# A change to a kernel

A Trainium2 kernel in raw Bass. Each change is traced through the code before it is run; then its result is given, and at the end why.

## The inputs

From the reference program:

~~~python
kernel_name = 'mk_flamingo_gated_d2_seqx_r8_3fdc34'
~~~

The reference program's inputs, by name, type and shape:

~~~text
x: float32 [4, 256, 256]
itok_BxS_13_99985: int32 [4, 256]
ctx_2048: float32 [4, 256, 256]
mask_BxSxS2_ff0: float32 [4, 256, 256]
g_xattn: float32 [2]
g_ffn: float32 [2]
L0_ffn_w_gate: float32 [1024, 256]
L0_ffn_w_up: float32 [1024, 256]
L0_ffn_w_down: float32 [256, 1024]
L1_xattn_wq: float32 [256, 256]
L1_xattn_bq: float32 [256]
L1_xattn_wk: float32 [256, 256]
L1_xattn_bk: float32 [256]
L1_xattn_wv: float32 [256, 256]
L1_xattn_bv: float32 [256]
L1_xattn_wo: float32 [256, 256]
L1_xattn_bo: float32 [256]
L1_ffn_positions: int32 [2, 128]
L1_ffn_ln1_w: float32 [256]
L1_ffn_ln2_w: float32 [256]
L1_ffn_q_w: float32 [3072, 256]
L1_ffn_kv_w: float32 [4160, 256]
L1_ffn_o_w: float32 [256, 2048]
L1_ffn_gate_w: float32 [16, 256]
L1_ffn_w1: float32 [16, 352, 256]
L1_ffn_w2: float32 [16, 256, 176]
L1_ffn_sh_gu_w: float32 [704, 256]
L1_ffn_sh_down_w: float32 [256, 352]
~~~

## The kernel

This version passes the check below. Parts that the changes do not touch are left out, as marked.

~~~python
import concourse.bass as bass
from concourse import mybir
from contextlib import ExitStack
P = 128
B, S, D = 4, 256, 256
T = B * S // P
TB = S // P
C = D // P
E0 = 4
VOCAB = 12500
F0 = 1024
FC = F0 // P
XH, XD = 16, 16
XG = 4
XA = XG * XD + XG
NH, HD, QHD = 16, 128, 192
E1, TOPK, I1 = 16, 4, 176
SHI = 2 * I1
ROUTED = E1 * I1 // P
CH = -(-(E1 * I1 + SHI) // P)
LAST = E1 * I1 + SHI - (CH - 1) * P
WCH = 4 * P + D
# ... lines 23 to 29 stand in the diff
def flamingo(nc, x, itok, ctxT, mask, gates, w_gate, w_up, w_down, wq, wkT, wvT, wo, bq, bkc, bv, bo,
             ln1c, ln2c, qwT, kwT, vwT, owT, gate_wT, w_moe, ident_d, tri_d, headmask_d, sel_d, out):
    f32, bf16, fp16 = mybir.dt.float32, mybir.dt.bfloat16, mybir.dt.float16
    ALU, ACT, AX = mybir.AluOpType, mybir.ActivationFunctionType, mybir.AxisListType
    ctx = ExitStack()
    with ctx:
        def sb(name, shape, dt=f32):
            return ctx.enter_context(nc.sbuf_tensor(name, shape, dt))
        def sem(name):
            return ctx.enter_context(nc.semaphore(name))
        xs = sb("xs", [P, T, D])
        ctxT_sb = sb("ctxT_sb", [P, C, B * S])
        hid = sb("hid", [P, T, D])
# ... lines 43 to 48 stand in the diff
        zbuf, ubuf, gubuf = (temps[:, 256 * i:256 * i + 256] for i in range(3))
# ... lines 50 to 55 left out
        oq = temps[:, 4608:4736].bitcast(bf16)
# ... lines 57 to 89 stand in the diff
        actE = armW[:, 1024:2048].bitcast(fp16).rearrange("p (r k n) -> p r k n", r=2, k=2)
        ident = sb("ident", [P, P])
# ... lines 92 to 97 stand in the diff
        hT = sb("hT", [P, C, P])
        qb = sb("qb", [P, 2, D], bf16)
# ... lines 100 to 106 stand in the diff
        tok_i = sb("tok_i", [P, T], mybir.dt.int32)
        tok = sb("tok", [P, T])
# ... lines 109 to 139 left out
        rdC = sb("rdC", [P, XH])
        mxD, nmD, rsD, riD = (sb(n, [P, 2, 2]) for n in ("mxD", "nmD", "rsD", "riD"))
        lg = sb("lg", [P, 2, 8, E1])
        lw = sb("lw", [P, 2, 3 * E1], bf16)
        wqo = hid[:, 0:4, :].rearrange("p (k c) n -> p k c n", k=2)
        diag = hid[:, 4:6, :].rearrange("p a (i n) -> p (a i) n", i=2)
        bank = [ctx.enter_context(nc.psum_tensor(f"bank{i}", [P, 512], f32)) for i in range(8)]
        def halfs(i):
            return bank[i][:, :].bitcast(bf16)
        names = ("x0 x1 tok gates ctx wkv consts raw biases wqo cols tri ln gw sel qw kw vw ow").split()
        ld = {n: sem("ld_" + n) for n in names}
        ld_mask = [sem(f"ld_mask{i}") for i in range(2)]
        ld_moe = [sem(f"ld_moe{i}") for i in range(len(LOADS))]
        st_out = sem("st_out")
        vec_step, pow_in, pow_out = sem("vec_step"), sem("pow_in"), sem("pow_out")
        (identb_ready, tg_ready, ones_ready, vaug_zero, kproj, kraw_ready, keysm_ready, vproj, v_ready, wabs_ready,
         wsum_ready, ternary_ready, xwb_ready, xwT_psum, xwT_ready, diag_ready, swb_psum, swb_ready) = (
            sem(n) for n in ("identb_ready tg_ready ones_ready vaug_zero kproj kraw_ready keysm_ready vproj v_ready "
# ... lines 158 to 163 left out
        (c_xq, c_xqTp, c_xqTs, c_qp, c_q, c_qTp, c_qTs, c_s, c_sm, c_nm, c_p, c_pTp, c_pTs, c_pv, c_pvs, c_oT, c_o,
         c_oqTp, c_oqTs, c_op, c_x3) = (
            sem("c_" + n) for n in "xq xqTp xqTs qp q qTp qTs s sm nm p pTp pTs pv pvs oT o oqTp oqTs op x3".split())
        (d_h, d_xn, d_vo, d_vofree, d_qkp, d_qs, d_s, d_sm, d_nm, d_e, d_p, d_pTp, d_pTs, d_a, d_as) = (
            sem("d_" + n) for n in "h xn vo vofree qkp qs s sm nm e p pTp pTs a as".split())
# ... lines 169 to 175 stand in the diff
            b, h = divmod(i, NH)
# ... lines 177 to 196 stand in the diff
        def misc_plan():
# ... lines 198 to 206 left out
        FRONT = T + 5
# ... lines 208 to 212 left out
        def _(sp):
# ... lines 214 to 220 left out
            sp.dma_start(tri[:, :], tri_d).then_inc(ld["tri"], 16)
            for i in range(2):
                sp.dma_start(maskt[:, i, :], mask[i]).then_inc(ld_mask[i], 16)
            for t in range(2, T):
# ... lines 225 to 240 stand in the diff
                sp.dma_start(armR[:, place[lo]:place[lo] + WCH * (hi - lo)],
                             w_moe[:, WCH * lo:WCH * hi]).then_inc(ld_moe[k], 16)
            for t in range(T):
                sp.wait_ge(e_out, t + 1)
# ... lines 245 to 273 left out
        def _(dve):
            steps = [0]
            def run(ins):
                steps[0] += 1
                ins.then_inc(vec_step, 1)
            def settle():
                dve.wait_ge(vec_step, steps[0])
            def step(ins):
                run(ins)
                settle()
# ... lines 284 to 355 left out
            def zsel(t):
                dve.wait_ge(a_z, 2 * t + 2)
                step(V.tensor_scalar(zbuf, bank[0][:, 0:D], em[:, 0, t:t + 1], None, ALU.mult))
                for e in range(1, E0):
                    ins = V.scalar_tensor_tensor(zbuf, bank[e // 2][:, D * (e % 2):D * (e % 2) + D],
# ... lines 361 to 368 left out
            def x1(t):
                dve.wait_ge(a_y, t + 1)
                for e in range(E0):
                    ins = V.scalar_tensor_tensor(xs[:, t, :], bank[e // 2][:, D * (e % 2):D * (e % 2) + D],
# ... lines 373 to 460 left out
            def c_back(t):
                dve.wait_ge(c_op, t + 1)
                step(V.scalar_tensor_tensor(obuf, bank[misc_bank("op", t)][:, 0:D], cc[:, t, 5:6],
                                            swb[:, 2:4, :].rearrange("p a n -> p (a n)"), ALU.mult, ALU.mult))
# ... lines 465 to 472 stand in the diff
                    if t < 2:
                        dve.wait_ge(a_hTp, T)
                        dve.wait_ge(b_xqTp, T)
                    else:
                        dve.wait_ge(d_vo, VO["T", (t - 2) // 2, t % 2] + 1)
                    step(V.tensor_tensor_reduce(out=hbuf[:, t % 2, :], in0=hid[:, t, :], in1=hid[:, t, :],
                                                scale=1.0 / D, scalar=0.0, op0=ALU.mult, op1=ALU.add,
                                                accum_out=mv[:, j + 1, 1:2]))
                    V.tensor_scalar(powin[:, j + 1:j + 2], mv[:, j + 1, 1:2], 1e-6, None,
                                    ALU.add).then_inc(pow_in, 1)
                    dve.wait_ge(pow_out, j + 2)
                    V.tensor_scalar(hbuf[:, t % 2, :], hid[:, t, :], rstd[:, j + 1:j + 2], None,
                                    ALU.mult).then_inc(d_xn, 1)
# ... lines 486 to 492 stand in the diff
                if kind in "TX":
                    if n == 0:
                        dve.wait_ge(ld["ln"], 32)
                    w = ln1_sb if kind == "T" else ln2_sb
# ... lines 497 to 512 stand in the diff
                    step(V.tensor_reduce(L[:, 0, 8:9], bank[p][:, 0:E1], AX.X, ALU.max, negate=True))
                    V.tensor_scalar(L[:, 1, :], bank[p][:, 0:E1], L[:, 0, 8:9], None, ALU.add).then_inc(d_vofree, 1)
                else:
                    dve.wait_ge(e_w, t + 1)
# ... lines 517 to 522 stand in the diff
                if a:
# ... lines 524 to 572 left out
                if i == 0:
                    ternary(0)
                    ternary(1)
                    dve.wait_ge(ld["x1"], 16)
                if g:
                    b_quant(i - 1)
# ... lines 579 to 607 stand in the diff
                step(V.reciprocal(riD[:, r, :], rsD[:, r, :]))
# ... lines 609 to 620 stand in the diff
                step(V.tensor_tensor_reduce(out=x2buf[:, t % TB, :], in0=hid[:, t, :], in1=hid[:, t, :], scale=1.0 / D,
                                            scalar=0.0, op0=ALU.mult, op1=ALU.add, accum_out=mv[:, j, 1:2]))
                V.tensor_scalar(powin[:, j:j + 1], mv[:, j, 1:2], 1e-6, None, ALU.add).then_inc(pow_in, 1)
                dve.wait_ge(pow_out, j + 1)
                V.tensor_scalar(x2buf[:, t % TB, :], hid[:, t, :], rstd[:, j:j + 1], None, ALU.mult).then_inc(e_x2, 1)
            def e_route(t):
                r = t % 2
                L = lg[:, r, :, :]
                mx8, pr, keep, w, r1, r2 = (L[:, i, :] for i in range(6))
                dve.wait_ge(e_ex, t + 1)
                step(V.tensor_reduce(mx8[:, 9:10], pr, AX.X, ALU.add))
                step(V.reciprocal(mx8[:, 10:11], mx8[:, 9:10]))
                step(V.tensor_scalar(pr, pr, mx8[:, 10:11], None, ALU.mult))
                step(V.max(mx8[:, 0:8], pr))
                step(V.memset(mx8[:, TOPK:8], 2.0))
                step(V.match_replace(out=keep, in_to_replace=mx8[:, 0:8], in_values=pr, imm_value=-1.0))
                step(V.tensor_scalar(keep, keep, 0.0, None, ALU.is_lt))
                step(V.tensor_tensor(w, keep, pr, ALU.mult))
                step(V.tensor_reduce(mx8[:, 9:10], w, AX.X, ALU.add))
                step(V.reciprocal(mx8[:, 10:11], mx8[:, 9:10]))
                step(V.tensor_scalar(w, w, mx8[:, 10:11], None, ALU.mult))
                if t >= 2:
                    dve.wait_ge(d_vo, VO["W", t // TB - 1, r] + 1)
                step(V.tensor_copy(lw[:, r, 0:E1], w))
                step(V.tensor_tensor(r1, w, lw[:, r, 0:E1], ALU.subtract))
# ... lines 646 to 685 stand in the diff
                g = thE[0:rows, r, :]
                dve.wait_ge(e_th, n + 1)
                step(V.scalar_tensor_tensor(g, g, 1.0, bank[2 * r][0:rows, :], ALU.add, ALU.mult))
                if c < ROUTED:
# ... lines 690 to 701 stand in the diff
                dve.wait_ge(e_yt, t + 1)
                step(V.scalar_tensor_tensor(hid[:, t, :], bank[t % 2][:, 0:D], YSCALE, hid[:, t, :], ALU.mult, ALU.add))
                V.scalar_tensor_tensor(xs[:, t, :], hid[:, t, :], tg[:, 3:4], xs[:, t, :], ALU.mult,
                                       ALU.add).then_inc(e_out, 1)
        @block.scalar
        def _(act):
            A = nc.scalar
# ... lines 709 to 717 left out
            def copy(dst, src, s):
                A.copy(dst, src).then_inc(s, 1)
# ... lines 720 to 782 left out
            def keys():
                act.wait_ge(ld["cols"], 16)
                for k in range(2 * C):
                    c, half = divmod(k, 2)
                    act.wait_ge(kproj, k + 1)
                    A.activation(kraw[:, c, 512 * half:512 * half + 512], bank[6 + k % 2][:, :], ACT.Identity,
                                 bias=bk_sb[:, c:c + 1]).then_inc(kraw_ready, 1)
            def magnitudes():
                act.wait_ge(ld["raw"], 48)
                for k in range(3):
                    if k:
# ... lines 794 to 799 stand in the diff
                a, g, m, s, r, o = (0 <= i - n < T for n in range(6))
# ... lines 801 to 844 left out
                if r:
                    c_pT(i - 4, 7)
# ... lines 847 to 873 stand in the diff
                    if g >= 2:
                        act.wait_ge(d_a, g - 1)
                    copy(probDT[:, g % 2, :], bank[4][:, 0:3 * P], d_pTs)
                if 1 <= i < G + 1:
# ... lines 878 to 894 stand in the diff
                act.wait_ge(e_gu, n + 1)
                if n >= 2:
                    act.wait_ge(e_act, n - 1)
# ... lines 898 to 904 stand in the diff
# ... lines 905 to 913 left out
        def _(pe):
            M = nc.tensor.matmul
            Tr = nc.tensor.transpose
            def keys():
                pe.wait_ge(ld["wkv"], 32)
                for k in range(2 * C):
                    c, half = divmod(k, 2)
# ... lines 921 to 926 left out
            def values(t):
# ... lines 928 to 931 left out
                for i in range(C):
# ... lines 933 to 938 stand in the diff
# ... lines 939 to 1065 left out
                last.then_inc(c_op, 1)
# ... lines 1067 to 1074 stand in the diff
                else:
# ... lines 1076 to 1088 left out
                elif kind == "W":
                    pe.wait_ge(e_w, t + 1)
# ... lines 1091 to 1122 stand in the diff
            pe.wait_ge(ld["ctx"], 16)
            for i in range(FRONT):
# ... lines 1125 to 1153 left out
                if i == 0:
# ... lines 1155 to 1158 left out
                    for k in range(2):
                        for c in range(C):
                            for n in range(C):
                                at = 512 * k + D * n + P * c
# ... lines 1163 to 1166 left out
                if i == FRONT - 1:
                    for u in range(TB):
# ... lines 1169 to 1176 stand in the diff
                if o:
# ... lines 1178 to 1194 left out
                unit(6)
# ... lines 1196 to 1210 stand in the diff
# ... lines 1211 to 1213 left out
                last.then_inc(d_pTp, 1)
            def d_pv(g):
# ... lines 1216 to 1218 left out
                if g >= 1:
                    pe.wait_ge(d_as, g)
                M(bank[5][:, 0:S], vals[:, b % 2, 0, HD * h:HD * h + HD], probDT[:, g % 2, 0:S], start=True, stop=False)
                M(bank[5][:, P:S], vals[:, b % 2, 1, HD * h:HD * h + HD], probDT[:, g % 2, S:3 * P],
                  start=False, stop=True).then_inc(d_a, 1)
# ... lines 1224 to 1230 stand in the diff
                if 1 <= i < G:
# ... lines 1232 to 1238 left out
                if h == 3:
# ... lines 1240 to 1264 stand in the diff
                    pe.wait_ge(e_gud, n - 1)
                for k in range(2):
# ... lines 1267 to 1283 stand in the diff
                    pe.wait_ge(e_yT, C)
# ... lines 1285 to 1291 left out
def kernel(**inputs):
# ... lines 1293 to 1296 left out
    def tiles(a):
        a = a.reshape(-1, P, a.shape[-1])
        return np.ascontiguousarray(a.transpose(1, 0, 2))
    def rows(v):
# ... lines 1301 to 1308 stand in the diff
                   np.float32(ASCALE).view(np.uint32) >> 16, 0).astype(np.uint16)
# ... lines 1310 to 1315 left out
    moe = np.zeros((P, CH, WCH), np.float32)
# ... lines 1317 to 1319 left out
    qw = g["L1_ffn_q_w"].reshape(NH, QHD, D)[:, :HD, :].reshape(NH * HD, D)
    kv = g["L1_ffn_kv_w"]
    arrays = {
# ... lines 1323 to 1336 left out
        "bv": rows(g["L1_xattn_bv"]),
# ... lines 1338 to 1347 stand in the diff
    }
# ... lines 1349 to 1358 left out
~~~

## The check

Each version is built for the chip and then run in the instruction-level simulator with its race detector on. The run must end, and the outputs must be finite and agree with the reference within bounds. A version can fail by a data race, a semaphore race, a deadlock, NaN or inf, wrong values, a read of memory that it has not written, or a refusal by the build. The simulator fills memory that was never written with NaN and refuses most reads of bytes that still belong to an earlier tile. The race detector takes semaphore waits and drains, with what follows from them, as order. Queue order serves between TensorE's matmuls and transposes, except in the row-tile case below; on another engine it does not order a compute instruction's write after an earlier compute instruction's read, whatever the distance. It also counts as data races, when nothing orders them, two engines on one PSUM bank and 32-partition quadrant, reads included; two matmuls from different row tiles of one tiling mode into one bank and quadrant; and two Pool instructions in which different Q7 cores both read or both write the same 16 partitions, the cores being counted from each operand's start partition. A wait on an engine's compute instruction covers its earlier compute instructions. Most reads of SBUF or PSUM bytes last written under another tensor's name are refused, padding included.

## Change 1, to the kernel above

~~~diff
--- before.py
+++ after.py
@@ -23,7 +23,7 @@
 MAGIC = 12582912.0
 NEG = -3.0e38
 SCALE = float(QHD) ** -0.5
-XSCALE, WSCALE, HSCALE = 2.0 ** 6, 2.0 ** 8, 2.0 ** 2
+XSCALE, WSCALE, QSCALE, HSCALE = 2.0 ** 6, 2.0 ** 8, 2.0 ** 6, 2.0 ** 2
 ASCALE = HSCALE / (WSCALE * XSCALE) ** 2
 YSCALE = 0.5 / (HSCALE * WSCALE)
 AHEAD = 6
@@ -43,6 +43,7 @@
         armK = sb("armK", [P, 16384])
         armR = sb("armR", [P, 20992])
         armW = sb("armW", [P, 3072])
+        xw8 = sb("xw8", [P, 4 * C * D // 2])
         keysm = armK[:, 0:8192].rearrange("p (b c h s) -> p b c h s", b=2, c=C, h=8)
         kraw = armK[:, 8192:10240].rearrange("p (c n) -> p c n", c=C)
         temps = armK[:, 10240:16384]
@@ -57,33 +58,45 @@
         oqT = temps[:, 4736:4864].bitcast(bf16).rearrange("p (c n) -> p c n", c=C)
         qTC = temps[:, 4864:5376].rearrange("p (r c n) -> p r c n", r=2, c=C)
         guT = temps[:, 5376:5632].rearrange("p (c n) -> p c n", c=C)
-        kw = armK[:, 0:4096].rearrange("p (c n) -> p c n", c=C)
-        qw = armK[:, 4096:8192].rearrange("p (c n) -> p c n", c=C)
-        ow = armK[:, 8192:12288].rearrange("p (h n) -> p h n", h=NH)
-        vw = armR[:, 16896:20992].rearrange("p (c n) -> p c n", c=C)
-        sel = armK[0:3 * E1, 12288:12288 + ROUTED * P // 2].bitcast(bf16)
-        wTb = armK[0:3 * E1, 13696:13696 + T * P // 2].bitcast(bf16)
-        x2s = armK[:, 14208:16256].bitcast(fp16).rearrange("p (k c n) -> p k c n", k=2, c=C)
+        sel = armK[0:3 * E1, 14336:14336 + ROUTED * P // 2].bitcast(bf16)
+        wTb = armK[0:3 * E1, 15744:15744 + T * P // 2].bitcast(bf16)
+        xT2 = armK[:, 12288:14336].bitcast(fp16).rearrange("p (k c n) -> p k c n", k=2, c=C)
         scores = armR[:, 0:8192].rearrange("p (r h s) -> p r h s", r=2, h=XH)
         vaug = armR[:, 8192:8192 + T * XH * XA].rearrange("p (t h a) -> p t h a", t=T, h=XH)
         probT = armR[:, 16896:20992].rearrange("p (h l n) -> p h l n", h=XH, l=TB)
         wraw = armR[:, 0:6144].rearrange("p (k n) -> p k n", k=3)
         xw = armR[:, 18944:20992].rearrange("p (k c n) -> p k c n", k=4, c=C)
         vals = armR[:, 0:8192].rearrange("p (r l n) -> p r l n", r=2, l=TB)
-        attnT = armR[:, 8192:12288].rearrange("p (h n) -> p h n", h=NH)
+        attnT = armR[:, 8192:12288].bitcast(fp16).rearrange("p (h k n) -> p h k n", h=NH, k=2)
         x2buf = armW[:, 2560:3072].rearrange("p (u n) -> p u n", u=TB)
         EARLY, FIRST = 6, 11
         SB = (4, 7)
         LOADS = ((0, EARLY), (EARLY, FIRST), (FIRST, 14), (14, 19), (19, CH))
         place = [12288 + WCH * c for c in range(FIRST)] + [WCH * c for c in range(CH - FIRST)]
-        def raw_chunk(c):
-            return armR[:, place[c]:place[c] + WCH]
-        def split_chunk(c):
-            a = armR[:, place[c - 1]:place[c - 1] + WCH] if c else xw8[:, 0:WCH]
-            return a.bitcast(fp16).rearrange("p (k n) -> p k n", k=2)
+        PIECE = 4 * D
+        PIECES = 4096 // PIECE
+        SPLITS = {}
+        for n in range(PIECES):
+            SPLITS["k", n] = (armK, PIECE * n), (armK, PIECE * (n - 1) if n else 8192)
+        for n in range(PIECES):
+            SPLITS["q", n] = (armK, 4096 + PIECE * n), (armK, 4096 + PIECE * (n - 1))
+        for n in range(PIECES):
+            SPLITS["v", n] = (armR, 16896 + PIECE * n), (armR, 16896 + PIECE * (n - 1)) if n else (armK, 7168)
+        for n in range(PIECES):
+            SPLITS["o", n] = ((armK, 9216 + PIECE * n) if n < 3 else (armR, 19968),
+                              (armK, 9216 + PIECE * (n - 1)) if n else (xw8, 0))
+        for n in range(CH):
+            SPLITS["moe", n] = (armR, place[n]), (armR, place[n - 1]) if n else (armK, 7168)
+        SPLIT = {key: n for n, key in enumerate(SPLITS)}
+        def raw_piece(kind, n):
+            (arm, at), size = SPLITS[kind, n][0], WCH if kind == "moe" else PIECE
+            return arm[:, at:at + size]
+        def split_piece(kind, n):
+            (arm, at), size = SPLITS[kind, n][1], WCH if kind == "moe" else PIECE
+            return arm[:, at:at + size].bitcast(fp16).rearrange("p (k n) -> p k n", k=2)
         gub = armW[:, 0:2048].bitcast(bf16).rearrange("p (k c n) -> p k c n", k=2, c=C)
         dnb = armW[:, 2048:3072].bitcast(bf16).rearrange("p (c n) -> p c n", c=FC)
-        qk = armW[:, 0:1024].rearrange("p (r n) -> p r n", r=2)
+        qk = armW[:, 0:1024].bitcast(fp16).rearrange("p (r k n) -> p r k n", r=2, k=2)
         probD = armW[:, 1024:1792].rearrange("p (r n) -> p r n", r=2)
         probDT = armW[:, 1792:2560].rearrange("p (r n) -> p r n", r=2)
         thE = armW[:, 0:1024].rearrange("p (r n) -> p r n", r=2)
@@ -92,6 +105,7 @@
         identb = sb("identb", [P, P], bf16)
         ones = sb("ones", [P, P])
         tri = sb("tri", [P, P])
+        trib = sb("trib", [P, P], bf16)
         headmask = sb("headmask", [P, 8])
         maskt = sb("maskt", [P, 2, S])
         hbuf = sb("hbuf", [P, 3, D])
@@ -100,7 +114,6 @@
         qTb = sb("qTb", [P, 2, C, P], bf16)
         bqb, bvb, bob = sb("bqb", [P, D]), sb("bvb", [P, D]), sb("bob", [P, D])
         swb = sb("swb", [P, 4, P])
-        xw8 = sb("xw8", [P, 4 * C * D // 2])
         xwb, xwT = (xw8[:, C * D * k:C * D * k + C * D].bitcast(bf16).rearrange("p (k c n) -> p k c n", k=2, c=C)
                     for k in range(2))
         gw = sb("gw", [P, C, E1])
@@ -169,7 +182,7 @@
         (e_x2, e_x2Tp, e_x2Ts, e_lg, e_lgs, e_ex, e_w, e_wTp, e_wTs, e_gu, e_wb, e_th, e_gud, e_act, e_dn, e_acc, e_yT,
          e_yt, e_out, e_prod, e_hi) = (
             sem("e_" + n) for n in "x2 x2Tp x2Ts lg lgs ex w wTp wTs gu wb th gud act dn acc yT yt out prod hi".split())
-        w_hi, w_lo = sem("w_hi"), sem("w_lo")
+        w_hi, w_lo, d_xT2, d_qh, d_ah, trib_ready = (sem(n) for n in "w_hi w_lo d_xT2 d_qh d_ah trib_ready".split())
         NV = TB * (NH * HD // 512)
         VO = {}
         def vo_step(i):
@@ -177,20 +190,29 @@
             todo = []
             if i == 0:
                 todo += [("T", 0, u) for u in range(TB)] + [("V", 0, u) for u in range(NV)]
-            if h == 12 and b + 1 < B:
-                todo += [("T", b + 1, u) for u in range(TB)] + [("V", b + 1, u) for u in range(NV)]
-            if b >= 1 and h in (3, 4, 5, 7):
-                kind = {3: "O", 4: "X", 5: "G", 7: "W"}[h]
+            if b + 1 < B and h == 11:
+                todo += [("T", b + 1, u) for u in range(TB)]
+            if b + 1 < B and h >= 12:
+                todo += [("V", b + 1, u) for u in range(2 * (h - 12), 2 * (h - 12) + 2)]
+            if b >= 1 and h in (3, 7, 8, 13):
+                kind = {3: "O", 7: "X", 8: "G", 13: "W"}[h]
                 todo += [(kind, b - 1, u) for u in range(TB)]
             return todo
         def vo_plan():
-            order = [key for i in range(STEPS) for key in vo_step(i)]
+            order = [key for i in range(STEPS) for key in vo_step(i)] + LATE
             for n, key in enumerate(order):
                 VO[key] = n
             return order
-        STEPS = B * NH + 8
+        STEPS = B * NH + 4
+        LATE_END = 8
+        LATE = [(kind, B - 1, u) for kind in "XGW" for u in range(TB)]
         VO_ORDER = vo_plan()
         VO_END = len(VO_ORDER)
+        XT2 = {key[:2]: 1 + n for n, key in enumerate([key for key in VO_ORDER if key[0] in "TX"])}
+        def weights_bank(n):
+            return 4 + n % 2 if n > LATE_END else 4
+        def vo_bank(key):
+            return 5 if key in LATE else 6 + VO[key] % 2
         MISC = {}
         READER = {"Th": a_hTs, "Tg": a_guTs, "TxB": b_xqTs, "TqB": b_qTs, "Dn": b_x2, "TxC": c_xqTs, "qp": c_q,
                   "TqC": c_qTs, "To": c_o, "Toq": c_oqTs, "op": c_x3}
@@ -225,16 +247,19 @@
                 sp.wait_ge(c_sm, XH * (t - 1))
                 sp.dma_start(maskt[:, t % 2, :], mask[t]).then_inc(ld_mask[t % 2], 16)
             sp.wait_ge(c_s, T * (T - TB))
-            sp.dma_start(kw, kwT).then_inc(ld["kw"], 16)
+            sp.dma_start(armK[:, 0:4096], kwT).then_inc(ld["kw"], 16)
             sp.wait_ge(c_s, T * T)
-            sp.dma_start(qw, qwT).then_inc(ld["qw"], 16)
+            sp.dma_start(armK[:, 4096:8192], qwT).then_inc(ld["qw"], 16)
             sp.wait_ge(c_pv, XG * T)
-            sp.dma_start(vw, vwT).then_inc(ld["vw"], 16)
+            sp.dma_start(armR[:, 16896:20992], vwT).then_inc(ld["vw"], 16)
             sp.wait_ge(c_x3, T)
-            sp.dma_start(ow, owT).then_inc(ld["ow"], 16)
+            sp.dma_start(armK[:, 9216:12288], owT[:, 0:3 * PIECE]).then_inc(ld["ow"], 16)
             sp.dma_start(sel, sel_d).then_inc(ld["sel"], 16)
             for k, (lo, hi) in enumerate(LOADS):
                 if k == 1:
+                    sp.wait_ge(w_lo, SPLIT["v", PIECES - 1] + 1)
+                    sp.dma_start(raw_piece("o", PIECES - 1), owT[:, 3 * PIECE:4 * PIECE]).then_inc(ld["ow"], 16)
+                    sp.wait_ge(w_lo, SPLIT["o", PIECES - 1] + 1)
                     sp.wait_ge(d_vo, VO["V", B - 1, NV - 1] + 1)
                 if k == 2:
                     sp.wait_ge(d_vo, VO["O", B - 1, TB - 1] + 1)
@@ -465,8 +490,8 @@
                 step(V.tensor_tensor(obuf, obuf, bob[:, :], ALU.add))
                 V.scalar_tensor_tensor(xs[:, t, :], obuf, tg[:, 1:2], xs[:, t, :], ALU.mult,
                                        ALU.add).then_inc(c_x3, 1)
-            def d_norm(b):
-                for t in range(TB * b, TB * b + TB):
+            def d_norm(t):
+                if True:
                     j = JOB["D", t]
                     ln_stats(("D", t), xs[:, t, :], 1e-5)
                     step(ln_norm(("D", t), xs[:, t, :], hid[:, t, :]))
@@ -486,7 +511,7 @@
             def vo_read(key):
                 kind, b, u = key
                 n = VO[key]
-                p = 6 + n % 2
+                p = vo_bank(key)
                 t = TB * b + u
                 if kind != "W":
                     dve.wait_ge(d_vo, n + 1)
@@ -497,16 +522,17 @@
                     run(V.tensor_scalar(ctxT_sb[:, 0, P * t:P * t + P], bank[p][:, 0:P], w[:, 0:1], None, ALU.mult))
                     V.tensor_scalar(ctxT_sb[:, 1, P * t:P * t + P], bank[p][:, P:2 * P], w[:, 1:2], None,
                                     ALU.mult).then_inc(d_vofree, 1)
-                    if kind == "X":
-                        dve.wait_ge(d_vofree, n + 1)
-                        full, hi, lo = (a[:, :, P * t:P * t + P] for a in (ctxT_sb, x2s[:, 0], x2s[:, 1]))
-                        step(V.tensor_scalar(hi, full, XSCALE, None, ALU.mult))
-                        run(V.scalar_tensor_tensor(lo, full, XSCALE, hi, ALU.mult, ALU.subtract))
+                    dve.wait_ge(d_vofree, n + 1)
+                    full, hi, lo = (a[:, :, P * t:P * t + P] for a in (ctxT_sb, xT2[:, 0], xT2[:, 1]))
+                    step(V.tensor_scalar(hi, full, XSCALE, None, ALU.mult))
+                    V.scalar_tensor_tensor(lo, full, XSCALE, hi, ALU.mult, ALU.subtract).then_inc(d_xT2, 1)
                 elif kind == "V":
                     l, q = divmod(u, NV // TB)
-                    V.tensor_copy(vals[:, b % 2, l, 512 * q:512 * q + 512], bank[p][:, :]).then_inc(d_vofree, 1)
+                    V.tensor_scalar(vals[:, b % 2, l, 512 * q:512 * q + 512], bank[p][:, :], 1 / (XSCALE * WSCALE),
+                                    None, ALU.mult).then_inc(d_vofree, 1)
                 elif kind == "O":
-                    V.tensor_tensor(hid[:, t, :], hid[:, t, :], bank[p][:, 0:D], ALU.add).then_inc(d_vofree, 1)
+                    V.scalar_tensor_tensor(hid[:, t, :], bank[p][:, 0:D], 1 / (QSCALE * WSCALE), hid[:, t, :],
+                                           ALU.mult, ALU.add).then_inc(d_vofree, 1)
                     dve.wait_ge(d_vofree, n + 1)
                 elif kind == "G":
                     L = lg[:, u, :, :]
@@ -517,6 +543,11 @@
                     dve.wait_ge(ld["sel"], 16)
                     dve.wait_ge(d_vo, n + 1)
                     V.tensor_copy(wTb[:, P * t:P * t + P], halfs(p)[0:3 * E1, 0:P]).then_inc(d_vofree, 1)
+            def split_lo(kind, n):
+                w = split_piece(kind, n)
+                dve.wait_ge(w_hi, SPLIT[kind, n] + 1)
+                V.scalar_tensor_tensor(w[:, 1, :], raw_piece(kind, n), WSCALE, w[:, 0, :], ALU.mult,
+                                       ALU.subtract).then_inc(w_lo, 1)
             int8_weights()
             for i in range(FRONT):
                 a, g, m, s, o = (0 <= i - n < T for n in (0, 1, 2, 3, 5))
@@ -579,29 +610,24 @@
                 if i == 1:
                     ternary(2)
                     int8_scales()
-                if i == 10:
-                    d_norm(0)
                 if s:
                     c_scores(i - 3, 7)
                 if i + 2 < T:
                     ln_stats(("A", i + 2), xs[:, i + 2, :], 1e-5)
+                if i == FRONT - 3:
+                    for u in range(TB):
+                        d_norm(u)
+                    for n in range(PIECES):
+                        split_lo("k", n)
+                if i == FRONT - 1:
+                    for n in range(PIECES):
+                        split_lo("q", n)
             def d_softmax(g):
                 r = g % 2
                 dve.wait_ge(d_s, g + 1)
-                if g >= 2:
-                    dve.wait_ge(d_pTp, g - 1)
-                V.tensor_tensor_reduce(out=probD[:, r, 0:P], in0=bank[2 + r][:, 0:P], in1=tri[:, :], scale=1.0,
-                                       scalar=NEG, op0=ALU.add, op1=ALU.max,
-                                       accum_out=mxD[:, r, 0:1]).then_inc(d_sm, 1)
-                run(V.tensor_copy(probD[:, r, P:2 * P], bank[2 + r][:, P:2 * P]))
-                run(V.tensor_reduce(mxD2[:, r, 0:1], bank[2 + r][:, P:2 * P], AX.X, ALU.max))
-                V.tensor_tensor_reduce(out=probD[:, r, 2 * P:3 * P], in0=bank[2 + r][:, 2 * P:3 * P], in1=tri[:, :],
-                                       scale=1.0, scalar=NEG, op0=ALU.add, op1=ALU.max,
-                                       accum_out=mxD[:, r, 1:2]).then_inc(d_sm, 1)
-                settle()
-                dve.wait_ge(d_sm, 2 * g + 2)
-                step(V.tensor_tensor(mxD[:, r, 1:2], mxD[:, r, 1:2], mxD2[:, r, 0:1], ALU.max))
-                V.tensor_scalar(nmD[:, r, :], mxD[:, r, :], -SCALE, None, ALU.mult).then_inc(d_nm, 1)
+                run(V.tensor_reduce(mxD[:, r, 0:1], bank[2 + r][:, 0:P], AX.X, ALU.max))
+                step(V.tensor_reduce(mxD[:, r, 1:2], bank[2 + r][:, P:3 * P], AX.X, ALU.max))
+                V.tensor_scalar(nmD[:, r, :], mxD[:, r, :], -SCALE / QSCALE ** 2, None, ALU.mult).then_inc(d_nm, 1)
             def d_normalise(g):
                 r = g % 2
                 dve.wait_ge(d_e, 2 * g + 2)
@@ -609,12 +635,14 @@
                 run(V.tensor_scalar(probD[:, r, 0:P], probD[:, r, 0:P], riD[:, r, 0:1], None, ALU.mult))
                 V.tensor_scalar(probD[:, r, P:3 * P], probD[:, r, P:3 * P], riD[:, r, 1:2], None,
                                 ALU.mult).then_inc(d_p, 1)
-                settle()
-            def d_attn(g):
-                dve.wait_ge(d_a, g + 1)
-                if g % NH == 0 and g:
-                    dve.wait_ge(d_vo, VO["O", g // NH - 1, TB - 1] + 1)
-                V.tensor_copy(attnT[:, g % NH, :], bank[5][:, 0:S]).then_inc(d_as, 1)
+            def d_qk_lo(g):
+                dve.wait_ge(d_qh, g + 1)
+                V.scalar_tensor_tensor(qk[:, g % 2, 1, :], bank[g % 2][:, :], QSCALE / (XSCALE * WSCALE),
+                                       qk[:, g % 2, 0, :], ALU.mult, ALU.subtract).then_inc(d_qs, 1)
+            def d_attn_lo(g):
+                dve.wait_ge(d_ah, g + 1)
+                V.scalar_tensor_tensor(attnT[:, g % NH, 1, :], bank[5][:, 0:S], QSCALE, attnT[:, g % NH, 0, :],
+                                       ALU.mult, ALU.subtract).then_inc(d_as, 1)
             def e_norm(t):
                 j = JOB["E", t]
                 dve.wait_ge(d_vo, VO["X", t // TB - 1, t % TB] + 1 if t >= TB else 1)
@@ -646,40 +674,40 @@
                 step(V.tensor_copy(lw[:, r, E1:2 * E1], r1))
                 step(V.tensor_tensor(r2, r1, lw[:, r, E1:2 * E1], ALU.subtract))
                 V.tensor_copy(lw[:, r, 2 * E1:3 * E1], r2).then_inc(e_w, 1)
-            def split_lo(c):
-                w = split_chunk(c)
-                dve.wait_ge(w_hi, c + 1)
-                V.scalar_tensor_tensor(w[:, 1, :], raw_chunk(c), WSCALE, w[:, 0, :], ALU.mult,
-                                       ALU.subtract).then_inc(w_lo, 1)
-            mxD2 = rdC[:, 0:4].rearrange("p (r n) -> p r n", r=2)
             dve.wait_ge(ld["tri"], 16)
+            V.tensor_copy(trib[:, :], tri[:, :]).then_inc(trib_ready, 1)
             G = B * NH
             for i in range(STEPS):
                 b, h = divmod(i, NH)
-                if h == 8 and b + 1 < B:
-                    d_norm(b + 1)
-                if h == 4 and b >= 1:
-                    for u in range(TB):
-                        e_norm(TB * (b - 1) + u)
-                if i == 0 or h != 3:
+                if 4 <= i < G + 4:
+                    d_attn_lo(i - 4)
+                if i == 0:
+                    d_qk_lo(0)
+                    for n in range(PIECES):
+                        split_lo("v", n)
+                if h != 3:
                     for key in vo_step(i):
                         if key[:2] != ("T", 0):
                             vo_read(key)
-                if h == 6 and b >= 1:
-                    for u in range(TB):
-                        e_route(TB * (b - 1) + u)
                 if 1 <= i <= G:
                     d_softmax(i - 1)
-                if 3 <= i <= G + 2:
-                    d_attn(i - 3)
+                if 1 <= i < G:
+                    d_qk_lo(i)
+                if i in (2, 3, 5, 6):
+                    split_lo("o", (2, 3, 5, 6).index(i))
+                if h in (5, 6) and b >= 1:
+                    e_norm(TB * (b - 1) + h - 5)
+                if h in (8, 9) and b + 1 < B:
+                    d_norm(TB * (b + 1) + h - 8)
+                if h in (10, 11) and b >= 1:
+                    e_route(TB * (b - 1) + h - 10)
                 if 1 <= i <= G:
                     d_normalise(i - 1)
                 if 0 <= i - G + NH < FIRST:
-                    split_lo(i - G + NH)
+                    split_lo("moe", i - G + NH)
                 if h == 3:
                     for key in vo_step(i):
-                        if key[:2] != ("T", 0):
-                            vo_read(key)
+                        vo_read(key)
             for n in range(2 * CH):
                 half, c = divmod(n, CH)
                 r, rows = n % 2, P if c < CH - 1 else LAST
@@ -690,12 +718,24 @@
                     V.tensor_tensor(g, g, bank[2 * r + 1][0:rows, :], ALU.mult).then_inc(e_gud, 1)
                     dve.wait_ge(e_gud, n + 1)
                     dve.wait_ge(e_wb, half * ROUTED + c + 1)
-                    V.tensor_tensor(g, g, bank[4 + r][:, :], ALU.mult).then_inc(e_prod, 1)
+                    V.tensor_tensor(g, g, bank[weights_bank(n)][:, :], ALU.mult).then_inc(e_prod, 1)
                 else:
                     V.scalar_tensor_tensor(g, g, ASCALE, bank[2 * r + 1][0:rows, :], ALU.mult,
                                            ALU.mult).then_inc(e_gud, 1)
                 if FIRST <= n + AHEAD < CH:
-                    split_lo(n + AHEAD)
+                    split_lo("moe", n + AHEAD)
+                for u in range(TB):
+                    t = T - TB + u
+                    if n == u:
+                        e_norm(t)
+                    if n == 2:
+                        vo_read(("X", B - 1, u))
+                    if n == 3:
+                        vo_read(("G", B - 1, u))
+                    if n == 4 + u:
+                        e_route(t)
+                    if n == 7:
+                        vo_read(("W", B - 1, u))
                 dve.wait_ge(e_hi, n + 1)
                 V.tensor_tensor(actE[0:rows, r, 1, :], g, actE[0:rows, r, 0, :], ALU.subtract).then_inc(e_act, 1)
             for t in range(T):
@@ -794,6 +834,22 @@
                         act.wait_ge(wabs_ready, k)
                     A.activation(armR[:, 6144:8192], wraw[:, k, :], ACT.Abs,
                                  accum_out=wsum[:, k:k + 1]).then_inc(wabs_ready, 1)
+            def split_hi(kind, n):
+                for k, (lo, hi) in enumerate(LOADS):
+                    if (kind, n) == ("moe", lo):
+                        act.wait_ge(ld_moe[k], 16)
+                if kind in "kqv" and n == 0:
+                    act.wait_ge(ld[kind + "w"], 16)
+                if kind == "o":
+                    act.wait_ge(ld["ow"], 32 if n == PIECES - 1 else 16)
+                if (kind, n) == ("k", 0):
+                    act.wait_ge(keysm_ready, C * B)
+                if (kind, n) == ("moe", 0):
+                    act.wait_ge(d_vo, VO["V", B - 1, NV - 1] + 1)
+                if SPLIT[kind, n]:
+                    act.wait_ge(w_lo, SPLIT[kind, n])
+                A.activation(split_piece(kind, n)[:, 0, :], raw_piece(kind, n), ACT.Copy,
+                             scale=WSCALE).then_inc(w_hi, 1)
             a_hT(0)
             keys()
             for i in range(FRONT):
@@ -847,27 +903,37 @@
                     c_oT_(i - 4)
                 if s:
                     c_exp(i - 3, 3)
-            def split_hi(c):
-                for k, (lo, hi) in enumerate(LOADS):
-                    if c == lo:
-                        act.wait_ge(ld_moe[k], 16)
-                if c:
-                    act.wait_ge(w_lo, c)
-                A.activation(split_chunk(c)[:, 0, :], raw_chunk(c), ACT.Copy, scale=WSCALE).then_inc(w_hi, 1)
+                if i == FRONT - 3:
+                    for n in range(PIECES):
+                        split_hi("k", n)
+                if i == FRONT - 1:
+                    for n in range(PIECES):
+                        split_hi("q", n)
+            def route_exp(b):
+                for u in range(TB):
+                    act.wait_ge(d_vofree, VO["G", b, u] + 1)
+                    A.activation(lg[:, u, 1, :], lg[:, u, 1, :], ACT.Exp).then_inc(e_ex, 1)
             G = B * NH
             act.wait_ge(ternary_ready, 3)
             for i in range(STEPS):
                 b, h = divmod(i, NH)
-                if h == 5 and b >= 1:
-                    for u in range(TB):
-                        t = TB * (b - 1) + u
-                        act.wait_ge(d_vofree, VO["G", b - 1, u] + 1)
-                        A.activation(lg[:, u, 1, :], lg[:, u, 1, :], ACT.Exp).then_inc(e_ex, 1)
+                if 4 <= i < G + 4:
+                    g = i - 4
+                    act.wait_ge(d_a, g + 1)
+                    if g % NH == 0 and g:
+                        act.wait_ge(d_vo, VO["O", g // NH - 1, TB - 1] + 1)
+                    A.activation(attnT[:, g % NH, 0, :], bank[5][:, 0:S], ACT.Copy, scale=QSCALE).then_inc(d_ah, 1)
+                if h == 9 and b >= 1:
+                    route_exp(b - 1)
                 if i < G:
                     act.wait_ge(d_qkp, i + 1)
                     if i >= 2:
                         act.wait_ge(d_s, i - 1)
-                    copy(qk[:, i % 2, :], bank[i % 2][:, :], d_qs)
+                    A.activation(qk[:, i % 2, 0, :], bank[i % 2][:, :], ACT.Copy,
+                                 scale=QSCALE / (XSCALE * WSCALE)).then_inc(d_qh, 1)
+                if i == 0:
+                    for n in range(PIECES):
+                        split_hi("v", n)
                 if 2 <= i < G + 2:
                     g = i - 2
                     act.wait_ge(d_pTp, g + 1)
@@ -878,17 +944,16 @@
                     g = i - 1
                     r = g % 2
                     act.wait_ge(d_nm, g + 1)
-                    if g == 0:
-                        act.wait_ge(ld["consts"], 32)
-                        act.wait_ge(ld["ln"], 32)
                     if g >= 2:
-                        act.wait_ge(d_p, g - 1)
-                    A.activation(probD[:, r, 0:P], probD[:, r, 0:P], ACT.Exp, bias=nmD[:, r, 0:1], scale=SCALE,
-                                 accum_out=rsD[:, r, 0:1]).then_inc(d_e, 1)
-                    A.activation(probD[:, r, P:3 * P], probD[:, r, P:3 * P], ACT.Exp, bias=nmD[:, r, 1:2], scale=SCALE,
-                                 accum_out=rsD[:, r, 1:2]).then_inc(d_e, 1)
+                        act.wait_ge(d_pTp, g - 1)
+                    A.activation(probD[:, r, 0:P], bank[2 + r][:, 0:P], ACT.Exp, bias=nmD[:, r, 0:1],
+                                 scale=SCALE / QSCALE ** 2, accum_out=rsD[:, r, 0:1]).then_inc(d_e, 1)
+                    A.activation(probD[:, r, P:3 * P], bank[2 + r][:, P:3 * P], ACT.Exp, bias=nmD[:, r, 1:2],
+                                 scale=SCALE / QSCALE ** 2, accum_out=rsD[:, r, 1:2]).then_inc(d_e, 1)
+                if i in (2, 3, 5, 6):
+                    split_hi("o", (2, 3, 5, 6).index(i))
                 if 0 <= i - G + NH < FIRST:
-                    split_hi(i - G + NH)
+                    split_hi("moe", i - G + NH)
             for n in range(2 * CH):
                 half, c = divmod(n, CH)
                 r, rows = n % 2, P if c < CH - 1 else LAST
@@ -898,7 +963,9 @@
                 A.activation(thE[0:rows, r, :], bank[2 * r][0:rows, :], ACT.Tanh,
                              scale=0.5 / (WSCALE * XSCALE)).then_inc(e_th, 1)
                 if FIRST <= n + AHEAD < CH:
-                    split_hi(n + AHEAD)
+                    split_hi("moe", n + AHEAD)
+                if n == 3:
+                    route_exp(B - 1)
                 if c < ROUTED:
                     act.wait_ge(e_prod, half * ROUTED + c + 1)
                 else:
@@ -933,6 +1000,7 @@
                     last = M(bank[6 + t % 2][:, 0:D], ctxT_sb[:, i, P * t:P * t + P], xw[:, 2, i, :],
                              start=i == 0, stop=i == C - 1)
                 last.then_inc(vproj, 1)
+            PARTS = ((0, 0), (0, 1), (1, 0))
             def misc(kind, t):
                 n = MISC[kind, t]
                 if n >= 2:
@@ -1067,8 +1135,10 @@
             def vo_make(key):
                 kind, b, u = key
                 n = VO[key]
-                p = 6 + n % 2
-                if n >= 2:
+                p = vo_bank(key)
+                if key in LATE:
+                    pe.wait_ge(d_vofree, n)
+                elif n >= 2:
                     pe.wait_ge(d_vofree, n - 1)
                 elif n:
                     pe.wait_ge(c_sm, XH * T)
@@ -1091,32 +1161,40 @@
                     last = Tr(halfs(p)[0:3 * E1, 0:P], lw[:, u, :], identb[:, :])
                 elif kind == "V":
                     l, q = divmod(u, NV // TB)
-                    pe.wait_ge(d_vofree, VO["T", b, TB - 1] + 1)
-                    pe.wait_ge(ld["vw"], 16)
-                    t = TB * b + l
+                    pe.wait_ge(d_xT2, XT2["T", b])
+                    pe.wait_ge(w_lo, SPLIT["v", q] + 1)
+                    t, w = TB * b + l, split_piece("v", q)
                     for i in range(C):
-                        last = M(bank[p][:, :], ctxT_sb[:, i, P * t:P * t + P], vw[:, i, 512 * q:512 * q + 512],
-                                 start=i == 0, stop=i == C - 1)
+                        for m, (x_, w_) in enumerate(PARTS):
+                            last = M(bank[p][:, :], xT2[:, x_, i, P * t:P * t + P], w[:, w_, 512 * i:512 * i + 512],
+                                     start=i == 0 and m == 0, stop=i == C - 1 and m == 2)
                 else:
-                    pe.wait_ge(ld["ow"], 16)
+                    pe.wait_ge(w_lo, SPLIT["o", PIECES - 1] + 1)
                     pe.wait_ge(d_as, NH * (b + 1))
                     for h in range(NH):
-                        last = M(bank[p][:, 0:D], attnT[:, h, P * u:P * u + P], ow[:, h, :], start=h == 0,
-                                 stop=h == NH - 1)
+                        q, at = divmod(h, NH // PIECES)
+                        for m, (x_, w_) in enumerate(PARTS):
+                            last = M(bank[p][:, 0:D], attnT[:, h, x_, P * u:P * u + P],
+                                     split_piece("o", q)[:, w_, D * at:D * at + D],
+                                     start=h == 0 and m == 0, stop=h == NH - 1 and m == 2)
                 last.then_inc(d_vo, 1)
             def d_qk(g):
                 b, h = divmod(g, NH)
-                pe.wait_ge(d_vofree, VO["T", b, TB - 1] + 1)
+                pe.wait_ge(d_xT2, XT2["T", b])
                 if g >= 2:
                     pe.wait_ge(d_qs, g - 1)
                 else:
                     pe.wait_ge(b_p, 2 * T)
-                    pe.wait_ge(ld["qw"], 16)
-                    pe.wait_ge(ld["kw"], 16)
-                for k, w in enumerate((qw, kw)):
+                q, at = divmod(h, NH // PIECES)
+                if b == 0:
+                    pe.wait_ge(w_lo, SPLIT["q", q] + 1)
+                for k, kind in enumerate("qk"):
                     for i in range(C):
-                        last = M(bank[g % 2][:, S * k:S * k + S], w[:, i, HD * h:HD * h + HD],
-                                 ctxT_sb[:, i, S * b:S * b + S], start=i == 0, stop=i == C - 1)
+                        for m, (w_, x_) in enumerate(PARTS):
+                            last = M(bank[g % 2][:, S * k:S * k + S],
+                                     split_piece(kind, q)[:, w_, 512 * i + HD * at:512 * i + HD * at + HD],
+                                     xT2[:, x_, i, S * b:S * b + S], start=i == 0 and m == 0,
+                                     stop=i == C - 1 and m == 2)
                 last.then_inc(d_qkp, 1)
             pe.wait_ge(identb_ready, 1)
             a_th_(0)
@@ -1169,8 +1247,6 @@
                         vo_make(("T", 0, u))
                 if o:
                     c_toq(i - 5)
-                if i == FRONT - 1:
-                    d_qk(0)
                 unit(3)
                 if i + 1 < T:
                     a_th_(i + 1)
@@ -1196,15 +1272,22 @@
                 unit(7)
                 if r:
                     c_pv_(i - 4, XG - 1)
+                if i == FRONT - 1:
+                    d_qk(0)
             def d_score(g):
                 pe.wait_ge(d_qs, g + 1)
                 if g >= 2:
-                    pe.wait_ge(d_nm, g - 1)
+                    pe.wait_ge(d_e, 2 * g - 2)
                 else:
                     pe.wait_ge(c_x3, T)
-                q, k = qk[:, g % 2, 0:S], qk[:, g % 2, S:2 * S]
-                M(bank[2 + g % 2][:, 0:P], q[:, 0:P], k[:, 0:P], start=True, stop=True)
-                M(bank[2 + g % 2][:, P:3 * P], q[:, P:S], k[:, 0:S], start=True, stop=True).then_inc(d_s, 1)
+                    pe.wait_ge(trib_ready, 1)
+                s, v = bank[2 + g % 2], qk[:, g % 2]
+                for m, (q, k) in enumerate(PARTS):
+                    M(s[:, 0:P], v[:, q, 0:P], v[:, k, S:S + P], start=m == 0, stop=False)
+                M(s[:, 0:P], identb[:, :], trib[:, :], start=False, stop=True)
+                for m, (q, k) in enumerate(PARTS):
+                    M(s[:, P:3 * P], v[:, q, P:S], v[:, k, S:2 * S], start=m == 0, stop=False)
+                M(s[:, 2 * P:3 * P], identb[:, :], trib[:, :], start=False, stop=True).then_inc(d_s, 1)
             def d_tp(g):
                 pe.wait_ge(d_p, g + 1)
                 if g >= 1:
@@ -1224,7 +1307,7 @@
             G = B * NH
             for i in range(STEPS):
                 b, h = divmod(i, NH)
-                if i == 0 or h != 3:
+                if h != 3:
                     for key in vo_step(i):
                         if key[:2] != ("T", 0):
                             vo_make(key)
@@ -1240,25 +1323,27 @@
                     for key in vo_step(i):
                         if key[:2] != ("T", 0):
                             vo_make(key)
-            PARTS = ((0, 0), (0, 1), (1, 0))
             def e_down(n):
                 half, c = divmod(n, CH)
                 r, rows = n % 2, P if c < CH - 1 else LAST
                 pe.wait_ge(e_act, n + 1)
+                if n == 0:
+                    pe.wait_ge(d_vofree, VO["O", B - 1, TB - 1] + 1)
                 if c == 0 and half == 1:
                     pe.wait_ge(e_yT, C)
-                w = split_chunk(c)[0:rows, :, 4 * P:WCH]
+                w = split_piece("moe", c)[0:rows, :, 4 * P:WCH]
                 for k in range(C):
                     for m, (a, b) in enumerate(PARTS):
                         last = M(bank[6 + k][:, :], w[:, a, P * k:P * k + P], actE[0:rows, r, b, :],
                                  start=c == 0 and m == 0, stop=c == CH - 1 and m == 2)
                 last.then_inc(e_dn, 1)
-            pe.wait_ge(d_vofree, VO_END)
             for n in range(2 * CH):
                 half, c = divmod(n, CH)
                 r, rows = n % 2, P if c < CH - 1 else LAST
                 if half == 0:
-                    pe.wait_ge(w_lo, n + 1)
+                    pe.wait_ge(w_lo, SPLIT["moe", n] + 1)
+                if n == LATE_END + 1:
+                    pe.wait_ge(d_vofree, VO_END)
                 if n == 0:
                     pe.wait_ge(ld["sel"], 16)
                 if n >= 2:
@@ -1267,17 +1352,22 @@
                     for i in range(C):
                         at = 2 * P * k + P * i
                         for m, (a, b) in enumerate(PARTS):
-                            last = M(bank[2 * r + k][0:rows, :], split_chunk(c)[:, a, at:at + rows],
-                                     x2s[:, b, i, 512 * half:512 * half + 512], start=i == 0 and m == 0,
+                            last = M(bank[2 * r + k][0:rows, :], split_piece("moe", c)[:, a, at:at + rows],
+                                     xT2[:, b, i, 512 * half:512 * half + 512], start=i == 0 and m == 0,
                                      stop=i == C - 1 and m == 2)
                 last.then_inc(e_gu, 1)
                 if c < ROUTED:
-                    if n >= 2:
+                    if 1 <= n <= LATE_END + 1:
+                        pe.wait_ge(e_prod, n)
+                    elif n >= 2:
                         pe.wait_ge(e_act, n - 1)
-                    M(bank[4 + r][:, :], sel[:, P * c:P * c + P], wTb[:, 512 * half:512 * half + 512],
+                    M(bank[weights_bank(n)][:, :], sel[:, P * c:P * c + P], wTb[:, 512 * half:512 * half + 512],
                       start=True, stop=True).then_inc(e_wb, 1)
                 if n >= 1:
                     e_down(n - 1)
+                for kind in {2: "X", 3: "G", 7: "W"}.get(n, ""):
+                    for u in range(TB):
+                        vo_make((kind, B - 1, u))
             e_down(2 * CH - 1)
             for t in range(T):
                 if t < 4:
@@ -1301,8 +1391,10 @@
         return np.ascontiguousarray(np.broadcast_to(v.reshape(1, -1), (P, v.size)))
     def flat(a):
         return np.ascontiguousarray(a.reshape(P, -1))
+    def pieces(w):
+        return flat(w.reshape(4, -1, C, P).transpose(3, 0, 2, 1))
     eye = np.eye(P, dtype=np.float32)
-    tri = np.where(np.tril(np.ones((P, P), bool)), 0.0, -1e9 / SCALE).astype(np.float32)
+    tri = np.where(np.tril(np.ones((P, P), bool)), 0.0, -1e9 / SCALE * QSCALE ** 2).astype(np.float32)
     heads = (np.arange(P)[:, None] // XD == np.arange(8)[None, :]).astype(np.float32)
     expert = np.arange(ROUTED * P) // I1
     sel = np.where(expert[None, :] == (np.arange(3 * E1) % E1)[:, None],
@@ -1338,10 +1430,10 @@
         "bo": rows(g["L1_xattn_bo"]),
         "ln1c": np.ascontiguousarray(g["L1_ffn_ln1_w"].reshape(C, P).T),
         "ln2c": np.ascontiguousarray(g["L1_ffn_ln2_w"].reshape(C, P).T),
-        "qwT": tiles(qw.T),
-        "kwT": tiles(kv[:NH * HD].T),
-        "vwT": tiles(kv[NH * HD:2 * NH * HD].T),
-        "owT": tiles(g["L1_ffn_o_w"].T),
+        "qwT": pieces(qw),
+        "kwT": pieces(kv[:NH * HD]),
+        "vwT": pieces(kv[NH * HD:2 * NH * HD]),
+        "owT": flat(tiles(g["L1_ffn_o_w"].T)),
         "gate_wT": tiles(g["L1_ffn_gate_w"].T),
         "w_moe": moe.reshape(P, -1),
         "ident_d": eye, "tri_d": tri, "headmask_d": heads, "sel_d": sel,
~~~

### Trace

Step 1. Hunks in order.
- Constants: QSCALE = 64 is added.
- xw8 is moved up. Views: sel, wTb and xT2 take new places in armK; kw, qw, vw and ow become pieces of 1024 words in a SPLITS chain; attnT and qk become fp16 pairs.
- trib is added; xw8's old declaration goes. Semaphores d_xT2, d_qh, d_ah and trib_ready are added.
- vo_step is re-timed, with LATE, XT2, weights_bank and vo_bank. STEPS is 68.
- SP: loads go to the new places; ow is loaded by two DMAs.
- DVE: d_norm per tile, vo_read scales and splits, split_lo, d_softmax reads PSUM, d_qk_lo and d_attn_lo, late routing inside the expert loop.
- ACT: split_hi, route_exp, hi halves of attnT and qk, Exp from PSUM.
- PE: three-part products, mask added by matmul, bank changes, late vo_make.
- Host: pieces(), tri scaled, layouts.

Step 2. Constants. T = 8, FRONT = 13, G = 64, ROUTED = 22, CH = 25, WCH = 768, PIECE = 1024, PIECES = 4. SPLIT: k 0–3, q 4–7, v 8–11, o 12–15, moe 16–40. xw8 keeps its size and trib adds 256 bytes per partition, so space hardly moves.

Step 3. Does a split overwrite a live raw piece? k0 goes to armK 8192:9216, kraw's bytes; `act.wait_ge(keysm_ready, C * B)` stands before it. k1 lands on 0:1024, raw k0, after `act.wait_ge(w_lo, SPLIT[kind, n])` = 1. q0 lands on 3072, raw k3, after w_lo 4. v0 lands on 7168:8192, raw q3, after w_lo 8. v3 lands on armR 18944:19968. o0 lands on xw8, and its data waits for a load that follows c_x3. o1 lands on 9216, raw o0. moe 0 lands on armK 7168, split v0, after the last V's d_vo. The chain is sound for its bytes.

Step 4. xT2 at armK 12288:14336 lies in temps 2048:4096. The temps views for that range are in lines 50–55, left out, as is the front's read of ("T", 0). Nothing can be concluded there. sel ends at 14336 + 1408 = 15744 and wTb at 16256; those are disjoint from xT2.

Step 5. SP's loads. ow now goes out as
`sp.dma_start(armK[:, 9216:12288], owT[:, 0:3 * PIECE]).then_inc(ld["ow"], 16)`
and later, at k == 1,
`sp.wait_ge(w_lo, SPLIT["v", PIECES - 1] + 1)` (w_lo ≥ 12) and
`sp.dma_start(raw_piece("o", PIECES - 1), ...).then_inc(ld["ow"], 16)`.
The readers use `act.wait_ge(ld["ow"], 32 if n == PIECES - 1 else 16)`. Can the wait for 16 be met by the second DMA?

Step 6. Between the two DMAs SP issues sel and moe load 0 and waits only on w_lo 12. That count comes from the DVE's split_lo("v", 3), which follows ACT's split_hi("v", 3) at step i = 0. Those need ld["vw"] and not ld["ow"]. ACT first waits on ld["ow"] at i = 2, for o0. So nothing makes the first ow DMA complete, or ACT's wait for 16 pass, before the second is issued: o0 itself waits for w_lo ≥ 12, the very count that releases SP. For the second DMA to be behind the wait, SP would need w_lo ≥ 13.

Step 7. Does the shared SP queue order the completions? The Trainium skill's DMA page says completion is not FIFO per issuing engine, and warns that with two DMAs in flight on one semaphore a wait can pass on a mixture of their increments, before the earlier has landed. So `ld["ow"] >= 16` can be met by a mixture that holds increments of the second transfer (1024 words per partition) while the first (3072 words) is still landing. ACT would then read raw o0 at armK 9216 early. The same holds for the waits of o1 and o2. The other shared load semaphores printed here are awaited at their full total (`ld["wkv"]` 32, `ld["raw"]` 48, `ld["ln"]` 32), and the mask loads have a semaphore per slot. This is a partial wait on a semaphore with two unordered increments.

Step 8. Remaining places: VO order. d_xT2 counts T and X reads in VO_ORDER, and XT2 keeps the last u of each pair: T0 gives 2, T1 gives 4, X0 6, T2 8. Matching. In LATE, bank 5 is made after `pe.wait_ge(d_vofree, n)`, which follows the DVE's last d_attn_lo.

Step 9. Expert phase without the old wait on VO_END. Half 0 reads xT2 and wTb for batches 0 and 1. X,1 is read at i = 39 and W,1 at i = 45; split_lo("moe", 0) runs at i = 48 on the same DVE, so w_lo ≥ 17 covers them. Batch 3 is needed only at n = 25, after `pe.wait_ge(d_vofree, VO_END)` at n = 9. Banks 6 and 7 are guarded at e_down(0) by O's d_vofree.

Step 10. Late loop progress. At n = 2 PE finishes e_down(1), then makes X; DVE reads X before e_act 3, which e_down(2) needs only afterwards. At n = 3 G is made after e_down(2); ACT's route_exp waits for the DVE's G read, which does not wait for ACT's hi of n = 3. At n = 4 e_route follows the Exp. No cycle. For n = 1 to 9, e_prod n protects bank 4.

Step 11. Scores. For g ≥ 2 PE waits d_e 2g − 2, both Exps of g − 2; DVE's maxima precede d_nm, which the Exps wait for. DVE and ACT reads of the bank are therefore ordered. The second group's start clears the bank's bits only after the first group's last matmul, and its mask adds onto columns already set. The mask, −1e9/SCALE·4096 ≈ −5.7e13, fits bf16. Operands are SBUF fp16 or bf16, outputs PSUM fp32. qk's d_qh to d_qs chain orders ACT's and the DVE's reads of banks 0 and 1.

Step 12. Weighing. Data chains, banks and late steps close where printed. What stays open is the wait of 16 on ld["ow"], with two DMAs of 16 that no wait separates. A detector that asks whether different increments can meet a wait should report it regardless of which transfer lands first in the simulated timing; any data race on the raw o bytes follows from it. The forecast is a semaphore race on ld["ow"].

Verdict before the run: it fails with a semaphore race (chance of passing: 14 in 100).

### Result

The version failed with a semaphore race.

~~~text
SemaphoreRace: Activation (I-4439) waits for semaphore $118 ld_ow >= 16, which can be met by SP (I-82) (incremented it to 16) and also by SP (I-86) (incremented it to 32): on hardware the wait may pass after either.
~~~

## Trying a fix

Steps 5 to 7 found it: the message's Activation wait for ld_ow >= 16 can be met by SP I-82 or I-86, the two ow DMAs. As step 6 reckons, SP must wait for w_lo 13; that also orders I-86 after the increments counted by the o1 and o2 waits.

~~~diff
--- before.py
+++ after.py
@@ -258,5 +258,5 @@
             for k, (lo, hi) in enumerate(LOADS):
                 if k == 1:
-                    sp.wait_ge(w_lo, SPLIT["v", PIECES - 1] + 1)
+                    sp.wait_ge(w_lo, SPLIT["o", 0] + 1)
                     sp.dma_start(raw_piece("o", PIECES - 1), owT[:, 3 * PIECE:4 * PIECE]).then_inc(ld["ow"], 16)
                     sp.wait_ge(w_lo, SPLIT["o", PIECES - 1] + 1)
~~~

w_lo 13 follows ACT's w_hi for o0, which follows its wait on the first ow transfer, so the second transfer starts behind both. It still covers w_lo 12, which frees raw v3. No cycle appears: o0 needs only the first DMA, already issued, and only o3 needs the second. No semaphore or space is added. The remaining risk is a fault in the rewritten expert phase or in left-out readers that this race hid. Chance of passing: 72 in 100.

The patched version passed the check.

The run confirms that w_lo 13 orders the second `ow` DMA well enough for the simulator; the patched version was not run on a chip. It cures the fault and gives up the overlap of o3's load with o0's split. The cause's "SP must wait for w_lo 13" is too strong: a semaphore of its own for the second DMA would also serve, and so would a wait of SP itself for `ld["ow"]` 16 before that DMA. The code shows no other place to mend.

## Why change 1 failed

The rule that decides the case is the check's own, printed in the message: no increment that the wait does not count may be able to meet it. Such an increment is safe when it is ordered after the wait, or after the increments that the wait counted.

A chip can be harmed: the Trainium skill's DMA page says that two DMAs in flight on one semaphore can let a wait pass before the earlier one has landed. Before the change one DMA loaded `ow`, so 16 was its whole count.

The trace in hindsight. The forecast was right, by the real cause. Steps 6 and 7 decided it: `w_lo` 12 releases both sides, so it puts the second DMA neither after ACT's wait nor after the first transfer's increments, and completion is not FIFO per issuing engine.

Step 10 is false in "For n = 1 to 9, e_prod n protects bank 4": in that range `weights_bank(n)` is 4 only up to n = 8. At n = 9 it is bank 5, which `pe.wait_ge(d_vofree, VO_END)` guards.

Step 4 left its doubt open because it rested on left-out lines about temps. The patched version keeps that placement and passes, which settles the doubt for the simulator only. No second fault was named, and none showed once the wait was mended; whether the raw o bytes also raced, as step 12 allows, no run tested.

To carry over. When one load is divided into several DMAs, check for each wait below the semaphore's total that the DMAs it does not count may issue only after the wait has passed, or only after the increments that it counts have arrived. Comparing the counts that release the two sides shows the first; where neither order holds, add one of them or give the parts separate semaphores.
